# A change to a kernel

A Trainium2 kernel in raw Bass. Each change is traced through the code before it is run; then its result is given, and at the end why.

## The inputs

From the reference program:

~~~python
kernel_name = 'mk_early_fusion_embed_d1_tok_img1024_r4_407cf3'
~~~

The reference program's inputs, by name, type and shape:

~~~text
x: float32 [8, 1, 256, 256]
x_txt: int32 [8, 128]
L0_tok_vector_field: float32 [256, 256, 2]
L0_tok_nabla_w: float32 [2, 1, 3, 3]
L0_tok_div_w: float32 [1, 2, 3, 3]
L0_txt_emb: float32 [8000, 256]
L0_txt_Wq: float32 [4, 256, 256]
L0_txt_Wk: float32 [4, 256, 256]
L0_txt_Wv: float32 [4, 256, 256]
L0_txt_Wc: float32 [4, 256, 256]
L0_txt_W1: float32 [4, 256, 1024]
L0_txt_b1: float32 [4, 1024]
L0_txt_W2: float32 [4, 1024, 256]
L0_txt_b2: float32 [4, 256]
L0_txt_g1: float32 [4, 256]
L0_txt_be1: float32 [4, 256]
L0_txt_g2: float32 [4, 256]
L0_txt_be2: float32 [4, 256]
L0_attn_sink_bias: float32 []
L0_attn_Wq: float32 [256, 256]
L0_attn_bq: float32 [256]
L0_attn_Wk: float32 [64, 256]
L0_attn_bk: float32 [64]
L0_attn_Wv: float32 [64, 256]
L0_attn_bv: float32 [64]
L0_attn_Wo: float32 [256, 256]
L0_attn_bo: float32 [256]
L0_ffn_W_fc: float32 [1024, 256]
L0_ffn_W_proj: float32 [256, 1024]
~~~

## The kernel

This version passes the check below. Parts that the changes do not touch are left out, as marked.

~~~python
from contextlib import ExitStack
import concourse.bass as bass
from concourse import mybir
F32 = mybir.dt.float32
BF16 = mybir.dt.bfloat16
I32 = mybir.dt.int32
U32 = mybir.dt.uint32
ALU = mybir.AluOpType
ACT = mybir.ActivationFunctionType
AX = mybir.AxisListType
P = 128
B, IMG = 8, 256
D, KC = 256, 2
SEQ = 128
VOCAB = 8000
LAYERS, TH, TKD, M = 4, 16, 16, 1024
MC = M // P
TOK = IMG + SEQ
TT = TOK // P
WIN, FH, FKV, HD = 64, 8, 2, 32
EPS = 1e-5
ITERS = 10
PAIRS = B // 2
RPP = IMG // 64
SLOTS = 2 * ITERS
HALF = 8
MASKED = -65536.0
STEPS = 5
SCALE_T = float(TKD) ** -0.5
SCALE_F = float(HD) ** -0.5
ORDER = [("A", 0), ("A", 1), ("F", 0), ("A", 2), ("F", 1), ("A", 3), ("F", 2), ("F", 3)]
SLOTS_IN = {"A": 3, "F": 2}
def build(nc, d, out):
    with ExitStack() as ctx:
        def sb(name, shape, dt=F32):
            return ctx.enter_context(nc.sbuf_tensor(name, shape, dt))
        def ps(name, shape, dt=F32):
            return ctx.enter_context(nc.psum_tensor(name, shape, dt))
        def sem(name):
            return ctx.enter_context(nc.semaphore(name))
        filtered = nc.dram_tensor("filtered", (2, B, IMG, IMG), F32, kind="Internal").ap()
# ... lines 42 to 65 left out
        w_attn = sb("w_attn", [P, KC, 4 * D])
        w1 = sb("w1", [P, KC, M])
        w2 = sb("w2", [P, MC, D])
# ... lines 69 to 71 left out
        qT = sb("qT", [P, KC, D])
        km_all = sb("km", [P, KC * 2 * HALF * P])
        km = km_all[:].rearrange("p (g t h k) -> p g t h k", g=KC, t=2, h=HALF)
        v = sb("v", [P, 2, TH, 2 * TKD])
        prob = sb("prob", [P, 2, HALF, P])
        probT = sb("probT", [P, HALF, P])
        neg_max = sb("neg_max", [P, 2, HALF])
        rden = sb("rden", [P, 2, KC, P])
        attnT = sb("attnT", [P, KC, D])
        hidT = sb("hidT", [P, MC, D])
        stats = sb("stats", [P, TT, 6])
        mv = sb("mv", [P, TT, 2])
        var_eps = sb("var_eps", [P, TT])
# ... lines 85 to 93 left out
        f_out = sb("f_out", [P, RPP, IMG])
# ... lines 95 to 103 left out
        bo_f = sb("bo_f", [P, D])
        sink = sb("sink", [P, 1])
        x = sb("x", [P, 2, TT, D])
        km_as = lambda k: km_all[:, k * TT * D:(k + 1) * TT * D]
        xn = km_as(0).rearrange("p (t n) -> p t n", t=TT)
        attn_f = km_as(1).rearrange("p (t n) -> p t n", t=TT)
        attnT_f = km_as(2).rearrange("p (c n) -> p c n", c=KC)
        xn2T = km_as(3).rearrange("p (c n) -> p c n", c=KC)
        xnT = sb("xnT", [P, KC, WIN + TOK])
        kT_f = sb("kT_f", [P, FKV, WIN + TOK])
        v_f = sb("v_f", [P, 2 * TT, FKV, HD + 1])
        sink_e = sb("sink_e", [P, 2, FH])
        rmax = sb("rmax", [P, 2, FH])
        den = sb("den", [P, FH])
        rden_f = sb("rden_f", [P, FH])
        xn2 = sb("xn2", [P, 2, TT, D])
        hid_f = o_all[:, :, :, :].rearrange("p a r c -> p (a r c)")[:, 0:MC * TOK].rearrange("p (m t) -> p m t", m=MC)
        qz = f3[:, :, :, :].rearrange("p a r c -> p (a r c)")[:, 0:4 * KC * TOK].rearrange("p (r c t) -> p r c t", r=4, c=KC)
        spare = vf[:, :, :, :].rearrange("p a r c -> p (a r c)")
        spare2 = vq[:, :, :, :].rearrange("p a r c -> p (a r c)")
        mem = spare[:, 0:TT * D]
        mem_t = spare[:, TT * D:2 * TT * D]
        spikes = spare2[:, 0:TT * D]
        def ringed(t):
            return t[:, 0:4 * (IMG + 2)].rearrange("p (r c) -> p r c", r=4)
        gen_u = ringed(x[:].rearrange("p a t n -> p (a t n)"))
        gen_p = [ringed(xn2[:].rearrange("p a t n -> p (a t n)")), ringed(prob[:].rearrange("p a h k -> p (a h k)"))]
        rows2 = lambda t: t.rearrange("p (r c) -> p r c", r=2)
        hid_flat = hidT[:].rearrange("p m n -> p (m n)")
        gen_vf = [rows2(hid_flat[:, 512 * k:512 * k + 512]) for k in range(2)]
# ... lines 134 to 138 left out
        ps_s = [ps(f"ps_s{i}", [P, HALF, P]) for i in range(2)]
# ... lines 140 to 144 left out
        t_flat = ps_t[:, :, :].rearrange("p a n -> p (a n)")
# ... lines 146 to 166 left out
        def _(sp):
# ... lines 168 to 187 left out
            with sp.If(which > 0):
                for k in range(2):
                    sp.dma_start(gen_vf[k], d["vf"][k].rearrange("(p r) c -> p r c", r=2)).then_inc(s["gen_vf_in"], 16)
                def ring_rows(t, done):
                    sp.dma_start(t[1:P, 0], t[0:P - 1, 2]).then_inc(done, 16)
                    sp.dma_start(t[0:P - 1, 3], t[1:P, 1]).then_inc(done, 16)
                with sp.Fori(0, B) as b:
                    sp.wait_ge(s["gen_free"], b + 1)
                    sp.dma_start(gen_o, d["o"][bass.ds(b, 1)].rearrange("b (p r) c -> p (b r) c", r=2)).then_inc(s["gen_o_in"], 16)
                    with sp.Fori(0, ITERS) as it:
                        sp.wait_ge(s["gen_u_done"], (ITERS + 1) * b + it + 2)
# ... lines 199 to 202 left out
                    sp.wait_ge(s["gen_out"], b + 1)
                    sp.dma_start(filtered[1][bass.ds(b, 1)].rearrange("b (p r) c -> p (b r) c", r=2), gen_w).then_inc(s["gen_st"], 16)
                sp.wait_ge(s["gen_st"], 16 * B)
            def store_pair(l):
                sp.wait_ge(s["act_img"], l + 1)
                dst = filtered[0].rearrange("(a b) (p r) c -> a (b p) r c", b=2, r=RPP)
                dst = dst[l] if isinstance(l, int) else dst[bass.ds(l, 1)].rearrange("a p r c -> p (a r) c")
                sp.dma_start(dst, f_out[:]).then_inc(s["st_img"], 16)
            with sp.Fori(0, LAYERS - 1) as l:
                sp.wait_ge(s["pe_wc"], 4 * l + 4)
                sp.dma_start(w_attn[:], d["w_attn"][bass.ds(l + 1, 1)].rearrange("a p c n -> p (a c) n")).then_inc(s["l_attn"], 16)
                sp.wait_ge(s["pe_ff1"], 16 * l + 16)
                sp.dma_start(w1[:], d["w1"][bass.ds(l + 1, 1)].rearrange("a p c n -> p (a c) n")).then_inc(s["l_w1"], 16)
                sp.wait_ge(s["pe_ff2"], 4 * l + 4)
                sp.dma_start(w2[:], d["w2"][bass.ds(l + 1, 1)].rearrange("a p c n -> p (a c) n")).then_inc(s["l_w2"], 16)
                sp.wait_ge(s["h_ready"], 4 * l + 8)
                sp.dma_start(vecs[:], d["vecs"][bass.ds(l + 1, 1)].partition_broadcast(P).rearrange("p a v n -> p (a v) n")).then_inc(s["l_vec"], 16)
                sp.wait_ge(s["act_ff1"], 16 * l + 16)
                sp.dma_start(b1[:], d["b1"][bass.ds(l + 1, 1)].rearrange("a p m -> p (a m)")).then_inc(s["l_bc"], 16)
                store_pair(l)
            store_pair(LAYERS - 1)
            sp.wait_ge(s["st_img"], 16 * PAIRS + 16)
            out_v = out.rearrange("b (t p) n -> b p t n", p=P)
            def load_x(b, j):
                src = filtered[bass.ds(which, 1), bass.ds(b, 1)].rearrange("w b (t p) c -> p (w b t) c", p=P)
                sp.dma_start(x[:, j, 0:2], src).then_inc(l_x[j], 16)
            def store(b, j):
                sp.wait_ge(s["f_out"], b + 1)
                sp.dma_start(out_v[bass.ds(b, 1)].rearrange("b p t n -> p (b t) n"), x[:, j]).then_inc(s["st_out"], 16)
            for j in range(2):
                load_x(j, j)
            with sp.Fori(0, B // 2 - 1) as g:
                for j in range(2):
                    store(2 * g + j, j)
                sp.wait_ge(s["st_out"], 32 * g + 48)
                for j in range(2):
                    load_x(2 * g + 2 + j, j)
            for j in range(2):
                store(B - 2 + j, j)
            sp.wait_ge(s["st_out"], 16 * B + 16)
        @block.gpsimd
        def _(pool):
            c = 0
            def const(ins):
                nonlocal c
                ins.then_inc(s["c_pool"], 1)
                c += 1
                pool.wait_ge(s["c_pool"], c)
            const(pool.memset(ones[:], 1.0))
            const(pool.memset(mask[:], 0.0))
            const(pool.affine_select(out=ident[:], in_=ones[:, 0:P], compare_op=ALU.is_equal, fill=0.0, base=0, pattern=[[-1, P]], channel_multiplier=1))
            const(pool.tensor_copy(ident_h[:], ident[:]))
            const(pool.affine_select(out=up_shift[:], in_=ones[:, 0:P], compare_op=ALU.is_equal, fill=0.0, base=-1, pattern=[[-1, P]], channel_multiplier=1))
            const(pool.affine_select(out=down_shift[:], in_=ones[:, 0:P], compare_op=ALU.is_equal, fill=0.0, base=1, pattern=[[-1, P]], channel_multiplier=1))
            const(pool.memset(up_shift[:, 63:64], 0.0))
            const(pool.memset(down_shift[:, 64:65], 0.0))
            const(pool.memset(edge[:], 0.0))
            const(pool.memset(edge[:, 63:64], -1.0))
            const(pool.memset(edge[:, 127:128], -1.0))
            const(pool.memset(pow_half[:], -0.5))
            const(pool.memset(eps_c[:], EPS))
            for first in range(2):
                for half in range(2):
                    m = mask[64 * half:64 * half + 64, first]
                    const(pool.affine_select(out=m, in_=m, compare_op=ALU.is_gt, fill=MASKED, base=0, pattern=[[0, 4], [1, P]], channel_multiplier=-1))
                    const(pool.affine_select(out=m, in_=m, compare_op=ALU.is_ge, fill=MASKED, base=WIN, pattern=[[0, 4], [-1, P]], channel_multiplier=1))
                    if first and half == 0:
                        const(pool.affine_select(out=m, in_=m, compare_op=ALU.is_ge, fill=MASKED, base=-WIN, pattern=[[0, 4], [1, P]], channel_multiplier=0))
            const(pool.memset(v_f[:, :, :, HD:], 1.0))
            const(pool.memset(v[:], 0.0))
            const(pool.memset(ones_pad[:], 0.0))
            for o in range(2):
                const(pool.memset(ones_pad[:, o, TKD * o:TKD * o + TKD], 1.0))
            for t in (xnT[:, :, 0:WIN], kT_f[:, :, 0:WIN], p0[:, :, 0:1]):
                const(pool.memset(t, 0.0))
            const(pool.memset(u[:, :, IMG:], -1.0))
            pool.wait_ge(s["c_idx"], 1)
            for b in range(B):
                pool.indirect_dma_start(h[:, b, :], None, d["emb"], bass.IndirectOffsetOnAxis(ap=tok_idx[:, b:b + 1], axis=0)).then_inc(s["g_emb"], 16)
            with pool.Fori(0, 2 * LAYERS * PAIRS) as n:
                pool.wait_ge(s["dve_stat"], n + 1)
                pool.tensor_tensor(var_eps[:, 0:2], mv[:, 0:2, 1], eps_c[:, 0:2], ALU.add).then_inc(s["pool_eps"], 1)
                pool.wait_ge(s["pool_eps"], n + 1)
                pool.tensor_tensor(rstd[:, 0:2], var_eps[:, 0:2], pow_half[:, 0:2], ALU.pow).then_inc(s["pool_rstd"], 1)
            with pool.Fori(0, 2 * B) as n:
                pool.wait_ge(s["f_stat"], n + 1)
                pool.tensor_tensor(var_eps[:], mv[:, :, 1], eps_c[:, 0:TT], ALU.add).then_inc(s["f_eps"], 1)
                pool.wait_ge(s["f_eps"], n + 1)
                pool.tensor_tensor(rstd[:], var_eps[:], pow_half[:, 0:TT], ALU.pow).then_inc(s["f_rstd"], 1)
        N_CONST = 13 + 9 + 5 + 3 + 1
        @block.tensor
        def _(pe_):
            mm, tr = pe_.matmul, pe_.transpose
            def filter_slot(l, k):
                if k % 2 == 0:
                    pe_.wait_ge(s["act_tanh"], ITERS * l + k // 2 + 1)
                    mm(halo[:, 0], up_shift[:], u[:, 0, 0:IMG], start=True, stop=False)
                    mm(halo[:, 0], edge[:], ones[0:1, 0:IMG], start=False, stop=True).then_inc(s["pe_halo"], 1)
                else:
                    pe_.wait_ge(s["dve_flux"], ITERS * l + k // 2 + 1)
                    mm(halo[:, 1], down_shift[:], p1[:, RPP - 1], start=True, stop=True).then_inc(s["pe_halo"], 1)
            def turn_h(l, place, bank):
                what, i = ORDER[place]
                pe_.wait_ge(s["h_ready"] if what == "A" else s["dve_ln1"], 4 * l + i + 1)
                for t in range(2):
                    for c in range(KC):
                        last = tr(bank[:, D * c + P * t:D * c + P * t + P], h[:, 2 * i + t, P * c:P * c + P], ident[:])
                last.then_inc(s["pe_hT"], 1)
            def scores(l, i, n):
                t, g = n // 2, n % 2
                if n == 0:
                    pe_.wait_ge(s["act_q"], 4 * l + i + 1)
                if n == 1:
                    pe_.wait_ge(s["act_v"], 4 * l + i + 1)
                if n < 2:
                    pe_.wait_ge(s["act_k"], 8 * l + 2 * i + g + 1)
                for half in range(2):
                    last = mm(ps_s[g][:, 4 * half:4 * half + 4].rearrange("p h k -> p (h k)"), qT[:, g, P * t:P * t + P],
                              km[:, g, t, 4 * half:4 * half + 4].rearrange("p h k -> p (h k)"), start=True, stop=True)
                last.then_inc(s["pe_s"], 1)
            def turn_probs(l, i, n, done):
                pe_.wait_ge(s["act_exp"], 16 * l + 4 * i + n + 1)
                if n == 0:
                    pe_.wait_ge(s["dve_ff2"], 4 * l + done + 1)
                    pe_.wait_ge(s["dve_wc"], 4 * l + i + 1)
                for hh in range(HALF):
                    last = tr(t_heads[:, hh], prob[:, n % 2, hh], ident[:])
                last.then_inc(s["pe_pT"], 1)
            def attend(l, i, n):
                t, g = n // 2, n % 2
                pe_.wait_ge(s["act_pT"], 16 * l + 4 * i + n + 1)
                for den in range(2):
                    for o in range(2):
                        for j in range(4):
                            hh = 2 * j + o
                            w = ones_pad[:, o] if den else v[:, t, HALF * g + hh]
                            last = mm(sums[t][32 * j:32 * j + 32, D * den + P * g:D * den + P * g + P], w, probT[:, hh],
                                      start=(o == 0), stop=(o == 1), skip_group_check=True)
                if g == 1:
                    last.then_inc(s["pe_o"], 1)
            def project(dst, w, m):
                for c in range(KC):
                    last = mm(dst, w_attn[:, c, D * w + P * m:D * w + P * m + P], hT[:, c], start=(c == 0), stop=(c == KC - 1))
                return last
            def ff1(l, i, ms):
                for m in ms:
                    for c in range(KC):
                        last = mm(quad[(m // 2 + 1) % 4][:, D * (m % 2):D * (m % 2) + D], w1[:, c, P * m:P * m + P], hT[:, c], start=(c == 0), stop=(c == KC - 1))
                    if m % 2:
                        last.then_inc(s["pe_ff1"], 1)
# ... lines 353 to 365 left out
            def part_a(l, i, place, done, slot, after_f):
# ... lines 367 to 378 left out
                filter_slot(l, slot + 1)
                turn_probs(l, i, 0, done)
                scores(l, i, 2)
                attend(l, i, 0)
                turn_probs(l, i, 1, done)
                scores(l, i, 3)
                filter_slot(l, slot + 2)
                attend(l, i, 1)
                turn_probs(l, i, 2, done)
                attend(l, i, 2)
                turn_probs(l, i, 3, done)
                turn_h(l, place + 1, quad[3])
                attend(l, i, 3)
                filter_slot(l, slot + 3)
# ... lines 393 to 416 left out
            with pe_.Fori(0, LAYERS) as l:
# ... lines 418 to 420 left out
                for place, (what, i) in enumerate(ORDER):
# ... lines 422 to 427 left out
                    slot += SLOTS_IN[what]
            def tile_scores(n, t):
                bank = ps_s[t % 2]
                if t == 2:
                    pe_.wait_ge(s["f_exp"], TT * n + 1)
                m = mask[:, 1 if t == 0 else 0].rearrange("p a k -> p (a k)")
                for hb in range(2):
                    flat = bank[:, 4 * hb:4 * hb + 4].rearrange("p h k -> p (h k)")
                    mm(flat, ident_h[:], m, start=True, stop=False, skip_group_check=True)
                    for hh in range(4 * hb, 4 * hb + 4):
                        r, c = hh % 4, hh // 4
                        for half in range(2):
                            at = P * t + WIN * half
                            last = mm(bank[WIN * half:WIN * half + WIN, hh], qz[:, r, c, at:at + WIN], kT_f[:, c, at:at + P],
                                      start=False, stop=(hh % 4 == 3), skip_group_check=True)
                last.then_inc(s["f_s"], 1)
            def tile_attend(n, t):
                pe_.wait_ge(s["f_exp"], TT * n + t + 1)
                if t == 0:
                    pe_.wait_ge(s["f_v"], n + 1)
                for hh in range(FH):
                    last = tr(t_heads[:, hh], prob[:, t % 2, hh], ident[:])
                last.then_inc(s["f_pT_ps"], 1)
                pe_.wait_ge(s["f_pT"], TT * n + t + 1)
                if t:
                    pe_.wait_ge(s["f_attn"], TT * n + t)
                for hh in range(FH):
                    for half in range(2):
                        last = mm(ps_m[WIN * half:WIN * half + WIN, 33 * hh:33 * hh + 33], probT[:, hh, WIN * half:WIN * half + WIN],
                                  v_f[:, 2 * t + half, hh // 4], start=True, stop=True)
                last.then_inc(s["f_o"], 1)
            def fuse_a(n, j):
                pe_.wait_ge(s["f_xn"], n + 1)
                for c in range(KC):
                    bank = ps_m if c == 0 else halo_flat
                    for t in range(TT):
                        last = tr(bank[:, P * t:P * t + P], xn[:, t, P * c:P * c + P], ident[:])
                last.then_inc(s["f_xnT_ps"], 1)
                pe_.wait_ge(s["f_xnT"], n + 1)
                for m in range(KC):
                    for c in range(KC):
                        last = mm(quad[m][:, 0:TOK], wq_f[:, c, P * m:P * m + P], xnT[:, c, WIN:], start=(c == 0), stop=(c == KC - 1))
                last.then_inc(s["f_q_ps"], 1)
                for m in range(FKV):
                    for c in range(KC):
                        last = mm(quad[2 + m][:, 0:TOK], wk_f[:, c, m], xnT[:, c, WIN:], start=(c == 0), stop=(c == KC - 1))
                last.then_inc(s["f_k_ps"], 1)
                pe_.wait_ge(s["f_z"], n - j + 1)
                pe_.wait_ge(s["f_y"], n + 1)
                for w in range(2 * TT):
                    for c in range(KC):
                        last = mm(ps_t[:, 0, 64 * w:64 * w + 64], xnT[:, c, WIN * w:WIN * w + P], wv_f[:, c], start=(c == 0), stop=(c == KC - 1))
                last.then_inc(s["f_v_ps"], 1)
                pe_.wait_ge(s["f_q"], n + 1)
                pe_.wait_ge(s["f_k"], n + 1)
                tile_scores(n, 0)
                tile_scores(n, 1)
                tile_attend(n, 0)
                tile_scores(n, 2)
                tile_attend(n, 1)
                tile_attend(n, 2)
                pe_.wait_ge(s["f_attn"], TT * n + TT)
                for c in range(KC):
                    bank = ps_m if c == 0 else halo_flat
                    for t in range(TT):
                        last = tr(bank[:, P * t:P * t + P], attn_f[:, t, P * c:P * c + P], ident[:])
                last.then_inc(s["f_oT_ps"], 1)
                pe_.wait_ge(s["f_oT"], n + 1)
                for t in range(TT):
                    for c in range(KC):
                        last = mm(t_flat[:, D * t:D * t + D], attnT_f[:, c, P * t:P * t + P], wo_f[:, c], start=(c == 0), stop=(c == KC - 1))
                last.then_inc(s["f_y_ps"], 1)
            def fuse_f(n, j):
                pe_.wait_ge(s["f_xn2"], n + 1)
                for c in range(KC):
                    bank = ps_m if c == 0 else halo_flat
                    for t in range(TT):
                        last = tr(bank[:, P * t:P * t + P], xn2[:, j, t, P * c:P * c + P], ident[:])
                last.then_inc(s["f_xn2T_ps"], 1)
                pe_.wait_ge(s["f_xn2T"], n + 1)
                for m in range(MC):
                    if m >= 4:
                        pe_.wait_ge(s["f_relu"], MC * n + m - 3)
                    for c in range(KC):
                        last = mm(quad[m % 4][:, 0:TOK], w_fc[:, c, P * m:P * m + P], xn2T[:, c], start=(c == 0), stop=(c == KC - 1))
                    last.then_inc(s["f_h_ps"], 1)
                pe_.wait_ge(s["f_y"], n + 3 - j)
                for t in range(TT):
                    for m in range(MC):
                        if t == 0:
                            pe_.wait_ge(s["f_sq"], MC * n + m + 1)
                        if t == 0 and m == 0 and j == 1:
                            pe_.wait_ge(s["f_z"], n + 1)
                        last = mm(t_flat[:, D * t:D * t + D], hid_f[:, m, P * t:P * t + P], w_pr[:, m], start=(m == 0), stop=(m == MC - 1))
                last.then_inc(s["f_z_ps"], 1)
            pe_.wait_ge(s["l_fus"], 16 * 11)
            with pe_.Fori(0, B // 2) as g:
# ... lines 525 to 529 left out
        def _(act):
            A = act.activation
            pending = []
            def flush():
                while pending:
                    pending.pop(0)()
            def filter_slot(l, k):
                if k % 2 == 0:
                    return
                def later():
                    act.wait_ge(s["dve_div"], ITERS * l + k // 2 + 1)
                    if k < SLOTS - 1:
                        A(u[:, :, 0:IMG], fa, ACT.Tanh).then_inc(s["act_tanh"], 1)
                    else:
                        act.wait_ge(s["st_img"], 16 * l + 16)
                        A(f_out[:], fa, ACT.Copy, scale=2.0).then_inc(s["act_img"], 1)
                pending.append(later)
            def exps(l, i, n):
                act.wait_ge(s["dve_max"], 16 * l + 4 * i + n + 1)
                for hh in range(HALF):
                    last = A(prob[:, n % 2, hh], ps_s[n % 2][:, hh], ACT.Exp, bias=neg_max[:, n % 2, hh:hh + 1])
                last.then_inc(s["act_exp"], 1)
            def probs_out(l, i, n):
                act.wait_ge(s["pe_pT"], 16 * l + 4 * i + n + 1)
                A(probT[:].rearrange("p h k -> p (h k)"), t_flat, ACT.Copy).then_inc(s["act_pT"], 1)
            def h_out(l, place, bank):
                act.wait_ge(s["pe_hT"], 8 * l + place + 1)
                A(hT[:].rearrange("p c n -> p (c n)"), bank, ACT.Copy).then_inc(s["act_hT"], 1)
            def keys_out(l, i, g):
                act.wait_ge(s["pe_k"], 8 * l + 2 * i + g + 1)
                for hh in range(HALF):
                    last = A(km[:, g, :, hh], quad[2 + g][:, 0:D].rearrange("p (t k) -> p t k", t=2), ACT.Copy, scale=head_mask[:, hh:hh + 1])
                last.then_inc(s["act_k"], 1)
            def part_a(l, i, place, slot):
                n = 4 * l + i + 1
                keys_out(l, i, 0)
                act.wait_ge(s["pe_q"], n)
                A(qT[:].rearrange("p c n -> p (c n)"), quad[1], ACT.Copy, scale=SCALE_T).then_inc(s["act_q"], 1)
                flush()
                act.wait_ge(s["pe_v"], n)
# ... lines 570 to 575 left out
                keys_out(l, i, 1)
                filter_slot(l, slot)
                flush()
                exps(l, i, 0)
                exps(l, i, 1)
                probs_out(l, i, 0)
                filter_slot(l, slot + 1)
                flush()
                exps(l, i, 2)
                probs_out(l, i, 1)
                exps(l, i, 3)
                probs_out(l, i, 2)
                probs_out(l, i, 3)
                h_out(l, place + 1, quad[3])
                filter_slot(l, slot + 2)
                flush()
# ... lines 592 to 607 left out
            with act.If(act.value_load(general[0:1, 0:1], min_val=0, max_val=1) > 0):
                own = gen_u[:, 1:3, 1:IMG + 1]
                def sigmoid(src, count):
                    act.wait_ge(s["gen_u_done"], count)
                    A(own, src, ACT.Tanh).then_inc(s["gen_tanh"], 1)
                    act.wait_ge(s["gen_tanh"], count)
                    A(own, own, ACT.Copy, scale=0.5, bias=0.5).then_inc(s["gen_u_done"], 1)
                act.wait_ge(s["gen_zero"], 1)
                with act.Fori(0, B) as b:
# ... lines 617 to 626 left out
            with act.Fori(0, LAYERS) as l:
                A(u[:, :, 0:IMG], o_all[:, bass.ds(l, 1)].rearrange("p a r c -> p (a r) c"), ACT.Tanh).then_inc(s["act_tanh"], 1)
                h_out(l, 0, ps_m[:])
                slot = 0
                for place, (what, i) in enumerate(ORDER):
                    (part_a if what == "A" else part_f)(l, i, place, slot)
                    slot += SLOTS_IN[what]
                flush()
            def tile_exps(n, t):
                act.wait_ge(s["f_max"], TT * n + t + 1)
                for hh in range(FH):
                    last = A(prob[:, t % 2, hh], ps_s[t % 2][:, hh], ACT.Exp, bias=neg_max[:, t % 2, hh:hh + 1])
                last.then_inc(s["f_exp"], 1)
                A(sink_e[:, t % 2], neg_max[:, t % 2], ACT.Exp, bias=sink[:]).then_inc(s["f_sink"], 1)
            def tile_probs(n, t):
                act.wait_ge(s["f_pT_ps"], TT * n + t + 1)
                A(probT[:].rearrange("p h k -> p (h k)"), t_flat, ACT.Copy).then_inc(s["f_pT"], 1)
            def halves(dst, n_sem, n, done):
                act.wait_ge(n_sem, n + 1)
                A(dst[0], ps_m[:, 0:TOK], ACT.Copy)
                A(dst[1], halo_flat[:, 0:TOK], ACT.Copy).then_inc(done, 1)
            def fuse_a(n, j):
                halves([xnT[:, c, WIN:] for c in range(KC)], s["f_xnT_ps"], n, s["f_xnT"])
                act.wait_ge(s["f_q_ps"], n + 1)
                for m in range(KC):
                    for r in range(4):
                        last = A(qz[:, r, m], quad[m][:, 0:TOK], ACT.Identity, scale=row_mask[:, r:r + 1], bias=bq_m[:, m, r:r + 1])
                last.then_inc(s["f_q"], 1)
                act.wait_ge(s["f_k_ps"], n + 1)
                for m in range(FKV):
                    last = A(kT_f[:, m, WIN:], quad[2 + m][:, 0:TOK], ACT.Identity, bias=bk_f[:, m:m + 1])
                last.then_inc(s["f_k"], 1)
                tile_exps(n, 0)
                tile_exps(n, 1)
                tile_probs(n, 0)
                tile_exps(n, 2)
                tile_probs(n, 1)
                tile_probs(n, 2)
                halves([attnT_f[:, c] for c in range(KC)], s["f_oT_ps"], n, s["f_oT"])
            def fuse_f(n):
                halves([xn2T[:, c] for c in range(KC)], s["f_xn2T_ps"], n, s["f_xn2T"])
                for m in range(MC):
                    act.wait_ge(s["f_h_ps"], MC * n + m + 1)
                    A(hid_f[:, m], quad[m % 4][:, 0:TOK], ACT.Relu).then_inc(s["f_relu"], 1)
            with act.Fori(0, B // 2) as g:
                for j in range(2):
                    fuse_a(2 * g + j, j)
                for j in range(2):
                    fuse_f(2 * g + j)
        @block.vector
        def _(dve):
            chain = [0]
            def tick(ins):
                chain[0] += 1
                ins.then_inc(s["chain"], 1)
                return chain[0]
            def link(ins):
                dve.wait_ge(s["chain"], tick(ins))
            def restart():
                dve.wait_ge(s["chain"], chain[0])
                dve.sem_clear(s["chain"])
                chain[0] = 0
            tt, ts, stt = dve.tensor_tensor, dve.tensor_scalar, dve.scalar_tensor_tensor
            for free in (s["dve_ff2"], s["dve_wc"], s["f_z"], s["f_y"]):
                dve.sem_inc(free, 1)
            for free in (s["st_img"], s["st_out"]):
                dve.sem_inc(free, 16)
            dve.wait_ge(s["l_tok"], 32)
            link(dve.tensor_copy(tok_f[:], tokens[:]))
            link(ts(tok_f[:], tok_f[:], float(-VOCAB), float(VOCAB - 1), ALU.max, ALU.min))
            link(ts(tok_neg[:], tok_f[:], 0.0, float(VOCAB), ALU.is_lt, ALU.mult))
            tt(tok_idx[:], tok_f[:], tok_neg[:], ALU.add).then_inc(s["c_idx"], 1)
            link(dve.memset(taps_std[:], 0.0))
            for at, val in ((4, -1.0), (7, 1.0), (13, -1.0), (14, 1.0), (19, -1.0), (22, 1.0), (30, -1.0), (31, 1.0)):
# ... lines 701 to 707 left out
            with dve.If(dve.value_load(general[0:1, 0:1], min_val=0, max_val=1) > 0):
                def taps9(dst, src, at, more):
                    for k in range(9):
                        view = src[:, k // 3:k // 3 + 2, k % 3:k % 3 + IMG]
                        if k == 0 and not more:
                            link(ts(dst, view, taps[:, at:at + 1], None, ALU.mult))
                        else:
                            link(stt(dst, view, taps[:, at + k:at + k + 1], dst, ALU.mult, ALU.add))
                dve.sem_inc(s["gen_free"], 1)
                dve.sem_inc(s["gen_u_done"], 1)
                for t in (*gen_p, gen_u):
                    last = dve.memset(t, 0.0)
                    tick(last) if t is not gen_u else last.then_inc(s["gen_zero"], 1)
                dve.wait_ge(s["gen_zero"], 1)
                dve.wait_ge(s["gen_vf_in"], 32)
                restart()
                with dve.Fori(0, B) as b:
# ... lines 725 to 727 left out
                    with dve.Fori(0, ITERS) as it:
# ... lines 729 to 736 left out
                        tick(tt(gen_p[0][:, 1:3, 1:IMG + 1], gen_q, gen_vf[0], ALU.mult))
                        tt(gen_p[1][:, 1:3, 1:IMG + 1], gen_q, gen_vf[1], ALU.mult).then_inc(s["gen_flux"], 1)
                        dve.wait_ge(s["gen_halo_p"], 64 * n)
                        taps9(gen_t, gen_p[0], 18, False)
# ... lines 741 to 778 left out
            def divergence(l, k):
                tick(tt(fa[:, 1:RPP], p1[:, 1:RPP], p1[:, 0:RPP - 1], ALU.subtract))
                dve.wait_ge(s["chain"], p0_done[0])
                tick(tt(fb, p0[:, :, 1:], p0[:, :, 0:IMG], ALU.subtract))
                dve.wait_ge(s["pe_halo"], SLOTS * l + k + 1)
                link(tt(fa[:, 0], p1[:, 0], halo[:, 1], ALU.subtract))
                link(tt(fa, fa, fb, ALU.add))
                tt(fa, o_all[:, bass.ds(l, 1)].rearrange("p a r c -> p (a r) c"), fa, ALU.subtract).then_inc(s["dve_div"], 1)
            def filter_slot(l, k):
                if k % 2 == 0:
                    flux(l, k)
                else:
                    divergence(l, k)
            def head_max(l, i, n):
                dve.wait_ge(s["pe_s"], 16 * l + 4 * i + n + 1)
                link(dve.tensor_reduce(rmax[:, n % 2], ps_s[n % 2][:], AX.X, ALU.max))
                ts(neg_max[:, n % 2], rmax[:, n % 2], -1.0, None, ALU.mult).then_inc(s["dve_max"], 1)
            def normalise(l, i, t):
                dve.wait_ge(s["pe_o"], 8 * l + 2 * i + t + 1)
                nums, dens = (sums[t][:, D * k:D * k + D].rearrange("p (c n) -> p c n", c=KC) for k in range(2))
                link(dve.reciprocal(rden[:, t], dens))
                tt(attnT[:, :, P * t:P * t + P], nums, rden[:, t], ALU.mult).then_inc(s["dve_attn"], 1)
            def moments(src, n, done):
                for t in range(n):
                    tick(dve.bn_stats(stats[:, t], src[:, t]))
                dve.wait_ge(s["chain"], chain[0])
                for t in range(n):
                    last = dve.bn_aggr(mv[:, t], stats[:, t])
                    tick(last) if t < n - 1 else last.then_inc(done, 1)
            def text_residual(n, i, ps_in, add, freed):
                hp = h[:, 2 * i:2 * i + 2]
                wide = lambda r: vecs[:, r].unsqueeze(1).to_broadcast([P, 2, D])
                tt(hp, ps_in.rearrange("p (t n) -> p t n", t=2), hp, ALU.add).then_inc(freed, 1)
                dve.wait_ge(freed, n + 1)
                if add is not None:
                    link(tt(hp, hp, wide(add), ALU.add))
                return hp, wide
            def norm_start(l, what, i, order):
# ... lines 817 to 826 left out
                def norm_end():
                    dve.wait_ge(s["dve_stat"], 8 * l + order)
                    dve.wait_ge(s["pool_rstd"], 8 * l + order)
                    for t in range(2):
                        tick(ts(hp[:, t], hp[:, t], mv[:, t, 0:1], rstd[:, t:t + 1], ALU.subtract, ALU.mult))
                    dve.wait_ge(s["chain"], chain[0])
                    gain, bias, done = (0, 1, s["dve_ln1"]) if what == "A" else (3, 4, s["h_ready"])
                    dve.wait_ge(s["l_vec"], 16 * l + 16)
                    link(tt(hp, hp, wide(gain), ALU.mult))
                    tt(hp, hp, wide(bias), ALU.add).then_inc(done, 1)
                return norm_end
            restart()
# ... lines 839 to 862 left out
                            norm_end()
                        filter_slot(l, slot + 1)
                        norm_end = norm_start(l, what, i, place + 1)
                    slot += SLOTS_IN[what]
                norm_end()
                restart()
            def joined_norm(n, src, dst, count, done):
                moments(src, TT, s["f_stat"])
                dve.wait_ge(s["f_stat"], count)
                dve.wait_ge(s["f_rstd"], count)
                for t in range(TT):
                    last = ts(dst[:, t], src[:, t], mv[:, t, 0:1], rstd[:, t:t + 1], ALU.subtract, ALU.mult)
                    tick(last) if t < TT - 1 else last.then_inc(done, 1)
            def tile_max(n, t):
                dve.wait_ge(s["f_s"], TT * n + t + 1)
                link(dve.tensor_reduce(rmax[:, t % 2], ps_s[t % 2][:], AX.X, ALU.max))
                ts(neg_max[:, t % 2], rmax[:, t % 2], sink[:], -1.0, ALU.max, ALU.mult).then_inc(s["f_max"], 1)
            def tile_normalise(n, t):
                dve.wait_ge(s["f_o"], TT * n + t + 1)
                dve.wait_ge(s["f_sink"], TT * n + t + 1)
                o = ps_m[:, 0:33 * FH].rearrange("p (h k) -> p h k", h=FH)
                link(tt(den[:].unsqueeze(2), o[:, :, HD:], sink_e[:, t % 2].unsqueeze(2), ALU.add))
                link(dve.reciprocal(rden_f[:], den[:]))
                tt(attn_f[:, t].rearrange("p (h k) -> p h k", h=FH), o[:, :, 0:HD], rden_f[:].unsqueeze(2).to_broadcast([P, FH, HD]), ALU.mult).then_inc(s["f_attn"], 1)
            def fuse_a(g, n, j):
                dve.wait_ge(l_x[j], 16 * g + 16)
                dve.wait_ge(s["st_out"], 32 * g + 16)
                ts(x[:, j, 2], h[:, bass.ds(n, 1)].rearrange("p a n -> p (a n)"), 1.0, None, ALU.mult).then_inc(s["f_xt"], 1)
                dve.wait_ge(s["f_xt"], n + 1)
                joined_norm(n, x[:, j], xn, 4 * g + 2 * j + 1, s["f_xn"])
                dve.wait_ge(s["f_v_ps"], n + 1)
                tt(v_f[:, :, :, 0:HD], ps_t[:, 0, 0:64 * 2 * TT].rearrange("p (w j k) -> p w j k", w=2 * TT, j=FKV),
                   bv_f[:].rearrange("p (j k) -> p j k", j=FKV).unsqueeze(1).to_broadcast([P, 2 * TT, FKV, HD]), ALU.add).then_inc(s["f_v"], 1)
                tile_max(n, 0)
                tile_max(n, 1)
                tile_normalise(n, 0)
                tile_max(n, 2)
                tile_normalise(n, 1)
                tile_normalise(n, 2)
                dve.wait_ge(s["f_y_ps"], n + 1)
                xj = x[:, j]
                tt(xj, t_flat[:, 0:TT * D].rearrange("p (t n) -> p t n", t=TT), xj, ALU.add).then_inc(s["f_y"], 1)
                dve.wait_ge(s["f_y"], n + 2)
                link(tt(xj, xj, bo_f[:].unsqueeze(1).to_broadcast([P, TT, D]), ALU.add))
                joined_norm(n, xj, xn2[:, j], 4 * g + 2 * j + 2, s["f_xn2"])
            def fuse_f(n, j):
                for m in range(MC):
                    dve.wait_ge(s["f_relu"], MC * n + m + 1)
                    tt(hid_f[:, m], hid_f[:, m], hid_f[:, m], ALU.mult).then_inc(s["f_sq"], 1)
                dve.wait_ge(s["f_z_ps"], n + 1)
                y = t_flat[:, 0:TT * D]
                flat = lambda a: a.rearrange("p t n -> p (t n)")
                xj = flat(x[:, j])
                tick(dve.tensor_copy(mem, y))
                link(ts(spikes, y, 1.0, None, ALU.is_gt))
                for step in range(1, STEPS):
                    last = stt(mem_t, mem, 0.9, y, ALU.mult, ALU.add)
                    if step == STEPS - 1:
                        last.then_inc(s["f_z"], 1)
                        dve.wait_ge(s["f_z"], n + 2)
                    else:
                        link(last)
                    link(stt(mem, mem, 1.0, mem_t, ALU.is_gt, ALU.subtract, reverse1=True))
                    link(stt(spikes, mem, 1.0, spikes, ALU.is_gt, ALU.add))
                stt(xj, spikes, 1.0 / STEPS, xj, ALU.mult, ALU.add).then_inc(s["f_out"], 1)
            with dve.Fori(0, B // 2) as g:
                for j in range(2):
                    fuse_a(g, 2 * g + j, j)
                for j in range(2):
                    fuse_f(2 * g + j, j)
                restart()
def kernel(**inputs):
    import numpy as np
    import concourse.bacc as _bacc
    from concourse import mybir as _mybir
    from concourse.bass_utils import run_bass_kernel_spmd as _run
    I = {k: np.asarray(v) for k, v in inputs.items()}
    def chunks(w):
        return np.ascontiguousarray(np.swapaxes(w.reshape(*w.shape[:-2], -1, P, w.shape[-1]), -3, -2))
    t = {n: I["L0_txt_" + n] for n in ("Wq", "Wk", "Wv", "Wc", "W1", "b1", "W2", "b2", "g1", "be1", "g2", "be2")}
    a = {n: I["L0_attn_" + n] for n in ("Wq", "bq", "Wk", "bk", "Wv", "bv", "Wo", "bo")}
    pos = np.arange(SEQ, dtype=np.float32)[:, None]
    div = np.exp(np.arange(0, D, 2, dtype=np.float32) * np.float32(-np.log(np.float32(10000.0)) / np.float32(D)))
    pe = np.zeros((SEQ, D), np.float32)
    pe[:, 0::2], pe[:, 1::2] = np.sin(pos * div), np.cos(pos * div)
    wk4 = np.stack([np.concatenate([a["Wk"][HD * j:HD * j + HD]] * 4, 0) for j in range(FKV)], 0).reshape(FKV * P, D).T
    arrays = {
        "o": I["x"].reshape(B, IMG, IMG),
        "tokens": I["x_txt"].T,
        "vf": np.transpose(I["L0_tok_vector_field"], (2, 0, 1))[::-1],
        "nabla_w": I["L0_tok_nabla_w"].reshape(18),
        "div_w": I["L0_tok_div_w"].reshape(18),
        "pe": pe,
        "emb": I["L0_txt_emb"],
        "w_attn": chunks(np.concatenate([t["Wq"], t["Wk"], t["Wv"], t["Wc"]], -1)),
        "w1": chunks(t["W1"]),
        "w2": chunks(t["W2"]),
        "vecs": np.stack([t["g1"], t["be1"], t["b2"], t["g2"], t["be2"]], 1),
        "b1": np.transpose(t["b1"].reshape(LAYERS, MC, P), (0, 2, 1)),
        "wq_f": chunks(a["Wq"].T),
        "wk_f": chunks(wk4).reshape(P, KC, FKV, P),
        "wv_f": chunks(a["Wv"].T),
        "wo_f": chunks(a["Wo"].T),
        "w_fc": chunks(I["L0_ffn_W_fc"].T),
        "w_pr": chunks(I["L0_ffn_W_proj"].T),
        "bq_f": a["bq"].reshape(KC, P).T,
        "bk_f": np.tile(a["bk"].reshape(FKV, HD), (1, 4)).T,
        "bv_f": a["bv"],
        "bo_f": a["bo"],
        "sink": I["L0_attn_sink_bias"].reshape(1),
    }
    nc = _bacc.Bacc("TRN2", target_bir_lowering=False, num_devices=1)
    feeds, d = {}, {}
    for name, arr in arrays.items():
        arr = np.ascontiguousarray(arr)
        feeds["in_" + name] = arr
        d[name] = nc.dram_tensor("in_" + name, arr.shape, _mybir.dt.from_np(arr.dtype), kind="ExternalInput").ap()
    out = nc.dram_tensor("out", (B, TOK, D), F32, kind="ExternalOutput").ap()
    build(nc, d, out)
    r = _run(nc, [feeds], core_ids=[0])
    return r.results[0]["out"]
~~~

## The check

Each version is built for the chip and then run in the instruction-level simulator with its race detector on. The run must end, and the outputs must be finite and agree with the reference within bounds. A version can fail by a data race, a semaphore race, a deadlock, NaN or inf, wrong values, a read of memory that it has not written, or a refusal by the build. The simulator fills memory that was never written with NaN and refuses most reads of bytes that still belong to an earlier tile.

## Change 1, to the kernel above

~~~diff
--- before.py
+++ after.py
@@ -124,6 +124,8 @@
         mem = spare[:, 0:TT * D]
         mem_t = spare[:, TT * D:2 * TT * D]
         spikes = spare2[:, 0:TT * D]
+        res = w2[:].rearrange("p m n -> p (m n)")[:, 0:2 * TT * D].rearrange("p (j t n) -> p j t n", j=2, t=TT)
+        y_in = w_attn[:].rearrange("p c n -> p (c n)")[:, 0:2 * TT * D].rearrange("p (j n) -> p j n", j=2)
         def ringed(t):
             return t[:, 0:4 * (IMG + 2)].rearrange("p (r c) -> p r c", r=4)
         gen_u = ringed(x[:].rearrange("p a t n -> p (a t n)"))
@@ -227,16 +229,16 @@
                 src = filtered[bass.ds(which, 1), bass.ds(b, 1)].rearrange("w b (t p) c -> p (w b t) c", p=P)
                 sp.dma_start(x[:, j, 0:2], src).then_inc(l_x[j], 16)
             def store(b, j):
-                sp.wait_ge(s["f_out"], b + 1)
-                sp.dma_start(out_v[bass.ds(b, 1)].rearrange("b p t n -> p (b t) n"), x[:, j]).then_inc(s["st_out"], 16)
+                sp.wait_ge(s["f_out"], b + 3)
+                sp.dma_start(out_v[bass.ds(b, 1)].rearrange("b p t n -> p (b t) n"), res[:, j]).then_inc(s["st_out"], 16)
             for j in range(2):
                 load_x(j, j)
             with sp.Fori(0, B // 2 - 1) as g:
                 for j in range(2):
+                    sp.wait_ge(s["f_y"], 2 * g + j + 2)
+                    load_x(2 * g + 2 + j, j)
+                for j in range(2):
                     store(2 * g + j, j)
-                sp.wait_ge(s["st_out"], 32 * g + 48)
-                for j in range(2):
-                    load_x(2 * g + 2 + j, j)
             for j in range(2):
                 store(B - 2 + j, j)
             sp.wait_ge(s["st_out"], 16 * B + 16)
@@ -382,8 +384,8 @@
                 attend(l, i, 0)
                 turn_probs(l, i, 1, done)
                 scores(l, i, 3)
+                attend(l, i, 1)
                 filter_slot(l, slot + 2)
-                attend(l, i, 1)
                 turn_probs(l, i, 2, done)
                 attend(l, i, 2)
                 turn_probs(l, i, 3, done)
@@ -441,13 +443,14 @@
                             last = mm(bank[WIN * half:WIN * half + WIN, hh], qz[:, r, c, at:at + WIN], kT_f[:, c, at:at + P],
                                       start=False, stop=(hh % 4 == 3), skip_group_check=True)
                 last.then_inc(s["f_s"], 1)
-            def tile_attend(n, t):
+            def tile_turn(n, t):
                 pe_.wait_ge(s["f_exp"], TT * n + t + 1)
                 if t == 0:
                     pe_.wait_ge(s["f_v"], n + 1)
                 for hh in range(FH):
                     last = tr(t_heads[:, hh], prob[:, t % 2, hh], ident[:])
                 last.then_inc(s["f_pT_ps"], 1)
+            def tile_attend(n, t):
                 pe_.wait_ge(s["f_pT"], TT * n + t + 1)
                 if t:
                     pe_.wait_ge(s["f_attn"], TT * n + t)
@@ -482,9 +485,12 @@
                 pe_.wait_ge(s["f_k"], n + 1)
                 tile_scores(n, 0)
                 tile_scores(n, 1)
+                tile_turn(n, 0)
+                tile_scores(n, 2)
                 tile_attend(n, 0)
-                tile_scores(n, 2)
+                tile_turn(n, 1)
                 tile_attend(n, 1)
+                tile_turn(n, 2)
                 tile_attend(n, 2)
                 pe_.wait_ge(s["f_attn"], TT * n + TT)
                 for c in range(KC):
@@ -579,10 +585,10 @@
                 exps(l, i, 0)
                 exps(l, i, 1)
                 probs_out(l, i, 0)
+                probs_out(l, i, 1)
                 filter_slot(l, slot + 1)
                 flush()
                 exps(l, i, 2)
-                probs_out(l, i, 1)
                 exps(l, i, 3)
                 probs_out(l, i, 2)
                 probs_out(l, i, 3)
@@ -659,20 +665,23 @@
                 tile_exps(n, 0)
                 tile_exps(n, 1)
                 tile_probs(n, 0)
+                tile_probs(n, 1)
                 tile_exps(n, 2)
-                tile_probs(n, 1)
                 tile_probs(n, 2)
                 halves([attnT_f[:, c] for c in range(KC)], s["f_oT_ps"], n, s["f_oT"])
-            def fuse_f(n):
+            def fuse_f(n, j):
                 halves([xn2T[:, c] for c in range(KC)], s["f_xn2T_ps"], n, s["f_xn2T"])
                 for m in range(MC):
                     act.wait_ge(s["f_h_ps"], MC * n + m + 1)
                     A(hid_f[:, m], quad[m % 4][:, 0:TOK], ACT.Relu).then_inc(s["f_relu"], 1)
+                act.wait_ge(s["f_z_ps"], n + 1)
+                act.wait_ge(s["f_out"], n + 1)
+                A(y_in[:, j], t_flat[:, 0:TT * D], ACT.Copy).then_inc(s["f_z"], 1)
             with act.Fori(0, B // 2) as g:
                 for j in range(2):
                     fuse_a(2 * g + j, j)
                 for j in range(2):
-                    fuse_f(2 * g + j)
+                    fuse_f(2 * g + j, j)
         @block.vector
         def _(dve):
             chain = [0]
@@ -691,6 +700,7 @@
                 dve.sem_inc(free, 1)
             for free in (s["st_img"], s["st_out"]):
                 dve.sem_inc(free, 16)
+            dve.sem_inc(s["f_out"], 2)
             dve.wait_ge(s["l_tok"], 32)
             link(dve.tensor_copy(tok_f[:], tokens[:]))
             link(ts(tok_f[:], tok_f[:], float(-VOCAB), float(VOCAB - 1), ALU.max, ALU.min))
@@ -866,6 +876,8 @@
                     slot += SLOTS_IN[what]
                 norm_end()
                 restart()
+            def order_of(g, j, which):
+                return 4 * g + {("x", 0): 1, ("x", 1): 2, ("res", 0): 3, ("res", 1): 4}[which, j]
             def joined_norm(n, src, dst, count, done):
                 moments(src, TT, s["f_stat"])
                 dve.wait_ge(s["f_stat"], count)
@@ -884,53 +896,60 @@
                 link(tt(den[:].unsqueeze(2), o[:, :, HD:], sink_e[:, t % 2].unsqueeze(2), ALU.add))
                 link(dve.reciprocal(rden_f[:], den[:]))
                 tt(attn_f[:, t].rearrange("p (h k) -> p h k", h=FH), o[:, :, 0:HD], rden_f[:].unsqueeze(2).to_broadcast([P, FH, HD]), ALU.mult).then_inc(s["f_attn"], 1)
-            def fuse_a(g, n, j):
+            def prepare(g, n, j):
                 dve.wait_ge(l_x[j], 16 * g + 16)
-                dve.wait_ge(s["st_out"], 32 * g + 16)
                 ts(x[:, j, 2], h[:, bass.ds(n, 1)].rearrange("p a n -> p (a n)"), 1.0, None, ALU.mult).then_inc(s["f_xt"], 1)
                 dve.wait_ge(s["f_xt"], n + 1)
-                joined_norm(n, x[:, j], xn, 4 * g + 2 * j + 1, s["f_xn"])
+                joined_norm(n, x[:, j], xn, order_of(g, j, "x"), s["f_xn"])
+            def fuse_a(g, n, j):
                 dve.wait_ge(s["f_v_ps"], n + 1)
                 tt(v_f[:, :, :, 0:HD], ps_t[:, 0, 0:64 * 2 * TT].rearrange("p (w j k) -> p w j k", w=2 * TT, j=FKV),
                    bv_f[:].rearrange("p (j k) -> p j k", j=FKV).unsqueeze(1).to_broadcast([P, 2 * TT, FKV, HD]), ALU.add).then_inc(s["f_v"], 1)
                 tile_max(n, 0)
                 tile_max(n, 1)
-                tile_normalise(n, 0)
                 tile_max(n, 2)
-                tile_normalise(n, 1)
-                tile_normalise(n, 2)
+                for t in range(TT):
+                    tile_normalise(n, t)
+                if j == 0:
+                    prepare(g, n + 1, 1)
                 dve.wait_ge(s["f_y_ps"], n + 1)
-                xj = x[:, j]
-                tt(xj, t_flat[:, 0:TT * D].rearrange("p (t n) -> p t n", t=TT), xj, ALU.add).then_inc(s["f_y"], 1)
+                dve.wait_ge(s["st_out"], 32 * g + 16)
+                rj = res[:, j]
+                tt(rj, t_flat[:, 0:TT * D].rearrange("p (t n) -> p t n", t=TT), x[:, j], ALU.add).then_inc(s["f_y"], 1)
                 dve.wait_ge(s["f_y"], n + 2)
-                link(tt(xj, xj, bo_f[:].unsqueeze(1).to_broadcast([P, TT, D]), ALU.add))
-                joined_norm(n, xj, xn2[:, j], 4 * g + 2 * j + 2, s["f_xn2"])
-            def fuse_f(n, j):
+                link(tt(rj, rj, bo_f[:].unsqueeze(1).to_broadcast([P, TT, D]), ALU.add))
+                joined_norm(n, rj, xn2[:, j], order_of(g, j, "res"), s["f_xn2"])
+            def squares(n):
                 for m in range(MC):
                     dve.wait_ge(s["f_relu"], MC * n + m + 1)
                     tt(hid_f[:, m], hid_f[:, m], hid_f[:, m], ALU.mult).then_inc(s["f_sq"], 1)
-                dve.wait_ge(s["f_z_ps"], n + 1)
-                y = t_flat[:, 0:TT * D]
-                flat = lambda a: a.rearrange("p t n -> p (t n)")
-                xj = flat(x[:, j])
-                tick(dve.tensor_copy(mem, y))
+            def spike_steps(n, j):
+                dve.wait_ge(s["f_z"], n + 2)
+                dve.wait_ge(s["f_out"], n + 2)
+                y = y_in[:, j]
+                rj = res[:, j].rearrange("p t n -> p (t n)")
+                tick(ts(mem, y, 1.0, None, ALU.mult))
                 link(ts(spikes, y, 1.0, None, ALU.is_gt))
                 for step in range(1, STEPS):
-                    last = stt(mem_t, mem, 0.9, y, ALU.mult, ALU.add)
-                    if step == STEPS - 1:
-                        last.then_inc(s["f_z"], 1)
-                        dve.wait_ge(s["f_z"], n + 2)
-                    else:
-                        link(last)
+                    link(stt(mem_t, mem, 0.9, y, ALU.mult, ALU.add))
                     link(stt(mem, mem, 1.0, mem_t, ALU.is_gt, ALU.subtract, reverse1=True))
                     link(stt(spikes, mem, 1.0, spikes, ALU.is_gt, ALU.add))
-                stt(xj, spikes, 1.0 / STEPS, xj, ALU.mult, ALU.add).then_inc(s["f_out"], 1)
-            with dve.Fori(0, B // 2) as g:
+                stt(rj, spikes, 1.0 / STEPS, rj, ALU.mult, ALU.add).then_inc(s["f_out"], 1)
+            def two_batches(g, last):
                 for j in range(2):
                     fuse_a(g, 2 * g + j, j)
                 for j in range(2):
-                    fuse_f(2 * g + j, j)
+                    squares(2 * g + j)
+                if not last:
+                    prepare(g + 1, 2 * g + 2, 0)
+                for j in range(2):
+                    spike_steps(2 * g + j, j)
                 restart()
+            prepare(0, 0, 0)
+            restart()
+            with dve.Fori(0, B // 2 - 1) as g:
+                two_batches(g, False)
+            two_batches(B // 2 - 1, True)
 def kernel(**inputs):
     import numpy as np
     import concourse.bacc as _bacc
~~~

### Trace

1. Hunks in order.
 - `res` is a view of `w2`, `y_in` a view of `w_attn`.
 - SP: stores read `res`, wait `f_out` b+3; loads of `x` wait `f_y` and precede the stores.
 - PE `part_a`: `attend(l, i, 1)` moves before `filter_slot(l, slot + 2)`.
 - PE fusion: `tile_attend` splits into `tile_turn` (f_pT_ps, t_heads) and `tile_attend` (ps_m); `tile_scores(n, 2)` moves up.
 - ACT `part_a`: `probs_out(1)` moves before the flush and `exps(2)`.
 - ACT fusion: `tile_probs(n, 1)` moves before `tile_exps(n, 2)`; `fuse_f` gains a copy of `t_flat` into `y_in` that increments `f_z`.
 - DVE: `f_out` starts at 2; `order_of`, `prepare`, `squares`, `spike_steps`, `two_batches`; `tile_max(n, 2)` moves before `tile_normalise(n, 0)`.

2. Do the views fit? `w2` is 8·256 = 2048 floats per partition and `res` needs 2·3·256 = 1536; `w_attn` is 2·1024 = 2048 and `y_in` needs 1536. First write of `res` follows `f_y_ps`, which PE raises after its layer loop, so PE has finished with `w2`. The write to `y_in` follows `f_z_ps`, later still. Whether another left-out name shares these buffers is not shown. Closed on the printed lines.

3. Is `x[:, j]` reloaded too early? `f_y` starts at 1, so after `fuse_a(n)` it is n+2. SP waits `2 * g + j + 2`, equal to n+2 with n = 2g+j. For g=0, j=0 the value is 2, after the add that last reads `x[:, 0]`. For g=2, j=1 it is 7 = 5+2. Column block 2 of `x` is written only by DVE. Closed by `sp.wait_ge(s["f_y"], 2 * g + j + 2)`.

4. Stores: `f_out` is 2 plus one per batch, so batch b leaves b+3, the value waited on. DVE waits `st_out` at 32g+16 before writing `res`: 16 initial plus 2g stores. Store 2g needs `spike_steps(2g)`, which comes after both `fuse_a` calls of that trip, so a later store cannot fill the count. The last pair g=3 waits 112 = 16+6·16. Closed.

5. Can SP and DVE block each other? In trip g DVE's `prepare(g + 1, 2 * g + 2, 0)` waits `l_x[0]` at 16g+32. That load is issued ahead of the stores and needs only `f_y`. The stores need `f_out`, made after `prepare`. For the last trip `prepare` is skipped. Closed.

6. Norm counts: the DVE order is x0, x1, res0, res1, which `order_of` gives as 4g+1 to 4g+4. Pool runs 2·8 = 16 turns, and there are 8 `prepare` plus 8 residual norms. `xn` is overwritten for n+1 only after `f_v_ps` of n, which PE raises after transposing `xn`. The `chain` counter begins each trip at 0, since a `restart()` precedes the loop and ends each trip. Closed.

7. `f_z`: the initial 1, then ACT's copies. PE at n=2g waits 2g+1, all earlier copies out of `t_flat`; at j=1 in `fuse_f` it waits n+1 = 2g+2, the copy for 2g. ACT waits `f_out` n+1, which is the spike of n-2; n=0 and n=1 pass on the initial 2. DVE waits `f_z` n+2, then its own `f_out` n+2. The ACT copy reads PSUM and writes SBUF, which is legal. Closed.

8. Layer part: ACT's `probs_out(1)` needs PE's `turn_probs(1)`, after `attend(0)`, which needs `probs_out(0)`, already issued. `attend(1)` needs only `act_pT`. `exps(2)` overwrites `prob[:, 0]` after `probs_out(0)`, hence after its transpose. The left-out flux and `part_a` lines are not guessed at. No fault in the printed lines.

9. Fusion progress. PE: scores 0, scores 1, turn 0, scores 2, attend 0, turn 1, attend 1, turn 2, attend 2. ACT: exps 0, exps 1, probs 0, probs 1, exps 2, probs 2. DVE: max 0, 1, 2, then normalise 0, 1, 2. At n=0, scores 2 needs `f_exp` 1; max 2 needs `f_s` 3, raised before attend 0; turn 1 needs `f_exp` 2 and attend 0; probs 1 needs turn 1; exps 2 needs `f_max` 3; attend 1 needs `f_attn` 1. No cycle. `t_heads` is rewritten by turn 1 only after attend 0 waited `f_pT` 1, and `probT` by probs 1 only after attend 0 finished. Closed.

10. The moved `tile_max(n, 2)` carries tile parity 0. What did the old place order? `tile_normalise(n, 0)` held `dve.wait_ge(s["f_sink"], TT * n + t + 1)` and read `sink_e[:, t % 2]`. Formerly both came before max 2; now both come after. Two buffers rest on this.

11. `neg_max[:, 0]`: at n=0 ACT does the eight exps of tile 0 and increments `f_exp` to 1, then a separate `A(sink_e[:, t % 2], neg_max[:, t % 2], ACT.Exp, bias=sink[:]).then_inc(s["f_sink"], 1)` reads `neg_max[:, 0]`. DVE's max 2 writes `neg_max[:, 0]` after `f_s` 3. PE's scores 2 waited `f_exp` 1, turn 0 waited `f_exp` 1 and `f_v` 1. None of these covers the sink activation, which sits behind the increment. DVE has not yet waited `f_sink`. The read and the write are unordered.

12. `sink_e[:, 0]`: ACT's tile 2 writes it after `f_pT_ps` 2 and `f_max` 3. `f_max` 3 is raised by max 2, before normalise 0 on DVE. `f_pT_ps` 2 comes from turn 1, behind attend 0, but `tile_attend(n, 0)` and `tile_turn(n, 1)` do not wait on `f_attn`. Normalise 0 reads `sink_e[:, 0]` after `f_o` 1 and `f_sink` 1, and nothing makes ACT's write wait for it. The Trainium skill's architecture page says engines run in parallel and synchronise only through semaphores, so timing (eight exps in between) gives no order. For n=7 the same values recur shifted by 21. Does a wait elsewhere repair it? The next wait joining ACT to normalise 0 is through attend 1's `f_attn` and then turn 2, after exps 2. This one stays open too.

13. Weighing: buffers, counts and progress close, but two pairs between ACT and DVE on SBUF lack any ordering, in every batch. First met is `neg_max[:, 0]` (sink activation of tile 0 against max 2), then `sink_e[:, 0]`. Values may well come out right by timing, yet the race detector should report the unordered accesses. The forecast is a data race.

Verdict before the run: it fails with a data race (chance of passing: 4 in 100).

### Result

The version failed with a data race.

~~~text
RaceCondition: Single-core race (core 0)
WRITE(neg_max) without proper synchronization with prior op READ(neg_max) which is Activation instruction #1137, but this WRITE is only synchronized with Activation instructions through #1136.
Prior Instruction I-2394 : ACT Activation out=[dt.float32@sink_e_set:[[16, 128], [1, 8]]] in=[dt.float32@neg_max_set:[[16, 128], [1, 8]], dt.float32@sink_set:[[1, 128], [1, 1]], 1, 0] func=ActivationFunctionType.Exp  update:S[f_sink]++1
Current Instruction I-3489 : DVE TensorScalarPtr wait:S[chain]>=3 out=[dt.float32@neg_max_set:[[16, 128], [1, 8]]] in=[dt.float32@rmax_set:[[16, 128], [1, 8]], dt.float32@sink_set:[[1, 128], [1, 1]], -1] op0=AluOpType.max reverse0=False op1=AluOpType.mult reverse1=False apply_transpose=False is_tensor_scalar_addr=False is_scalar_tensor_tensor=False is_tensor_tensor_scan=False negate_second_output=False  update:S[f_max]++1
~~~

## Trying a fix

Trace step 11 found this fault: I-2394, Activation #1137, reads `neg_max` for `f_sink`; I-3489 is the DVE write for `f_max`, ordered only through #1136. The repair here waits for tile 0's `f_sink`. For step 12's `sink_e` pair it adds a wait on `f_attn` too.

~~~diff
--- before.py
+++ after.py
@@ -644,4 +644,6 @@
                     last = A(prob[:, t % 2, hh], ps_s[t % 2][:, hh], ACT.Exp, bias=neg_max[:, t % 2, hh:hh + 1])
                 last.then_inc(s["f_exp"], 1)
+                if t == 2:
+                    act.wait_ge(s["f_attn"], TT * n + 1)
                 A(sink_e[:, t % 2], neg_max[:, t % 2], ACT.Exp, bias=sink[:]).then_inc(s["f_sink"], 1)
             def tile_probs(n, t):
@@ -889,4 +891,6 @@
                 dve.wait_ge(s["f_s"], TT * n + t + 1)
                 link(dve.tensor_reduce(rmax[:, t % 2], ps_s[t % 2][:], AX.X, ALU.max))
+                if t == 2:
+                    dve.wait_ge(s["f_sink"], TT * n + 1)
                 ts(neg_max[:, t % 2], rmax[:, t % 2], sink[:], -1.0, ALU.max, ALU.mult).then_inc(s["f_max"], 1)
             def tile_normalise(n, t):
~~~

`f_sink` at `TT * n + 1` orders tile 0's read before `neg_max` is overwritten; `f_attn` at `TT * n + 1` orders normalise 0 before `sink_e` is overwritten. Neither wait closes a cycle: the tile 0 sink needs only its own maximum, and normalise 0 needs attend 0, max 2 and probs 0, all ahead of ACT's new wait. The remaining risk is a hidden fault in the new `res` and `y_in` views or in left-out lines, which weighs little. Chance of passing: 86 in 100.

The patched version passed the check.

The run confirms that the patched version, which was not run on a chip, ends without a reported race and with matching values. It does not prove the `f_attn` hunk alone, as no run had only one of the two waits. The patch cures both pairs. It gives up some overlap: ACT's tile 2 sink activation now follows the whole of `tile_normalise(n, 0)`. `tile_probs(n, 2)` already did, since it needs turn 2, which PE issues after attend 1 and its wait on `f_attn`.

## Why change 1 failed

The deciding rule comes from the message and the code: a write needs a semaphore path from an earlier read on another engine, and an increment covers nothing issued after it.

In the passing kernel `tile_normalise(n, 0)` stood before `tile_max(n, 2)`, and its wait on `f_sink` ordered the `neg_max` pair. PE's `f_pT` wait in `tile_attend(n, 0)` stood before `tile_scores(n, 2)` as well. For `sink_e`, DVE's order put normalise 0 before the `f_max` that tile 2's activation awaits.

On a chip the order is equally missing, since the Trainium skill's architecture page has engines synchronise only through semaphores. For `neg_max`, a wrong value would need the activation to lag behind PE's scores and DVE's reduction; not run.

The trace in hindsight. Step 11 decided it.

Step 5 is false where it says the `l_x[0]` load "is issued ahead of the stores and needs only `f_y`": for g of 1 or more it also stands in SP's queue behind the previous trip's stores, which wait `f_out`. Those spikes precede on DVE, so no deadlock follows.

Step 3's "Column block 2 of `x` is written only by DVE" holds only within the fusion part: `gen_u` is a view of `x`, and ACT's `sigmoid` writes part of that block in the general branch. This does not touch the reload that step 3 closes.

Step 12's second pair, `sink_e[:, 0]`, follows from the printed waits, but the failing run stopped on `neg_max` and did not show it. The patched version orders it by ACT's wait on `f_attn`.

Steps 2 and 8 leave unprinted lines open.

To carry over. When a wait-bearing block is moved behind a write that reuses a buffer, or behind an increment that releases such a write, list every reader of the old contents, including one issued after the semaphore increment that later work waits on, and find which remaining wait or queue order covers it.
